# A change to a kernel

A Trainium2 kernel in raw Bass. Each change is traced through the code before it is run; then its result is given, and at the end why.

## The inputs

From the reference program:

~~~python
kernel_name = 'mk_lm_tower_d1_tok_ids256_r4_71a524'
~~~

The reference program's inputs, by name, type and shape:

~~~text
x: int32 [32, 512]
mask_BS_i0_1: int32 [32, 512]
itok_BS_0_299: int32 [32, 512]
L0_tok_skill_w: float32 [21]
L0_tok_skill_b: float32 [21]
L0_tok_att_w: float32 [21]
L0_tok_att_b: float32 [21]
L0_tok_mast_w: float32 [22]
L0_tok_mast_b: float32 [22]
L0_tok_proj_w: float32 [64, 64]
L0_tok_proj_b: float32 [64]
L0_attn_E: float32 [64, 256]
L0_attn_Dx: float32 [256, 64]
L0_attn_Dy: float32 [256, 64]
L0_ffn_gamma: float32 [64]
L0_ffn_beta: float32 [64]
L0_ffn_Wr: float32 [64, 8]
L0_ffn_br: float32 [8]
L0_ffn_W1: float32 [8, 64, 128]
L0_ffn_b1: float32 [8, 128]
L0_ffn_W2: float32 [8, 128, 64]
L0_ffn_b2: float32 [8, 64]
~~~

## The kernel

This version passes the check below. Parts that the changes do not touch are left out, as marked.

~~~python
from contextlib import ExitStack
import numpy as np
import concourse.bass as bass
from concourse import mybir
F32 = mybir.dt.float32
F16 = mybir.dt.float16
BF16 = mybir.dt.bfloat16
I32 = mybir.dt.int32
U32 = mybir.dt.uint32
ALU = mybir.AluOpType
ACT = mybir.ActivationFunctionType
AX_X = mybir.AxisListType.X
P = 128
B, S = 32, 512
C = S // P
J = B * C
D = 64
NS = 256
NK = NS // P
E = 8
HID = 128
NP = E // 2
# ... lines 23 to 25 left out
PIECES = 3
KF = NF * PIECES * PIECES
DECAY = 0.97
EPS = 1e-5
L1_EPS = 1e-12
RSQRT_SEED = float(0x5F3759DF)
OFF = [0, 512, 896, 1152]
WIDE = [S - P * sc for sc in range(C)]
CAUSAL = OFF[-1] + WIDE[-1]
GROUP = 8
NG = J // GROUP
# ... lines 37 to 40 left out
    def __init__(self, eng, sem, base=0):
        self.eng, self.sem, self.base, self.n = eng, sem, base, 0
# ... lines 43 to 45 left out
    def last(self):
        self.eng.wait_ge(self.sem, self.base + self.n)
def wait(eng, sem, value):
    if not isinstance(value, int) or value > 0:
        eng.wait_ge(sem, value)
def program(nc, x, r, skill_w, skill_b, att_w, att_b, mast_w, mast_b, proj_w, proj_b, Ea, Dx, Dy, gamma, beta,
            Wr, br, W1, b1, W2, b2, ident, masks, decays, out):
    with ExitStack() as ctx:
        def sb(name, shape, dt=F32):
            return ctx.enter_context(nc.sbuf_tensor(name, shape, dt))
        def sem(name):
            return ctx.enter_context(nc.semaphore(name))
        def scratch(name, shape, dt):
# ... lines 59 to 65 stand in the diff
        xi, ri = sb("xi", [J, P], I32), sb("ri", [J, P], I32)
        xf, rf = sb("xf", [J, P]), sb("rf", [J, P])
        ident_f, mask_sb = sb("ident_f", [P, P]), sb("mask_sb", [P, 2 * P])
        causal_f = mask_sb[:, P:2 * P]
        ident_h, ident_b = sb("ident_h", [P, P], F16), sb("ident_b", [P, P], BF16)
        upto_b = sb("upto_b", [P, P], BF16)
        dec = sb("dec", [P, 2 * C + E])
        fold_f = sb("fold_f", [P, D])
        skill_T, right_T = sb("skill_T", [P, J]), sb("right_T", [P, J])
        skill_row = sb("skill_row", [J, P], BF16)
        right_parts = sb("right_parts", [P, J, 4], BF16)
# ... lines 77 to 79 left out
        table = sb("table", [NF, D + NS])
        table_c, table_cT = sb("table_c", [NF, D]), sb("table_cT", [D, NF])
        table_m = sb("table_m", [NF, 1])
        table_p = sb("table_p", [NF, PIECES, D + NS], BF16)
# ... lines 84 to 90 stand in the diff
        bet_wide = sb("bet_wide", [D, P])
        w1_sb, w1g = sb("w1_sb", [D, E, HID]), sb("w1g", [D, E, HID])
        w1T = sb("w1T", [HID, E, D])
        w1_scale, w1_inv = sb("w1_scale", [HID, E]), sb("w1_inv", [HID, E])
        w1_p = sb("w1_p", [HID, 2, E, 2, D], F16)
        w1k = sb("w1k", [P, 2, E, HID], F16)
        b1_sb, b1T = sb("b1_sb", [E, HID]), sb("b1T", [HID, E])
        w2_sb = sb("w2_sb", [HID, E, D])
        b2_sb, b2_pair = sb("b2_sb", [NP, P]), sb("b2_pair", [P, NP])
        wr_sb, wr_g, wr_r = sb("wr_sb", [P, E]), sb("wr_g", [P, E]), sb("wr_r", [P, E])
        wr_p = sb("wr_p", [P, PIECES, E], BF16)
        br_sb = sb("br_sb", [P, E])
        attempts = sb("attempts", [P, J])
        valid, feat_t = sb("valid", [P, J]), sb("feat_t", [P, J])
        feat = sb("feat", [P, NF, J])
        feat_r = sb("feat_r", [P, NF, J])
        stat_h0 = sb("stat_h0", [P, J, 6])
        mean_h0, var_h0 = sb("mean_h0", [P, J]), sb("var_h0", [P, J])
# ... lines 109 to 115 stand in the diff
        feat_k = sb("feat_k", [P, J * P], BF16)
        same = sb("same", [P, 2, C * (S + P)], BF16)
        def over(array, at, *shape):
# ... lines 119 to 126 stand in the diff
        factor = over(same_flat, 0, 2, S)
        xs = over(parts_flat, 2 * S, NK, S)
        pm = over(parts_flat, 9 * S, CAUSAL)
        ub, ub_t = over(same_flat, 2 * S, C, D), over(same_flat, 2 * S + C * D, C, D)
        aT, a_sq, ones_d = sb("aT", [P, 2 * P]), sb("a_sq", [P, 2 * P]), sb("ones_d", [P, 2, 2])
        ys = over(parts_flat, 4 * S, NK, S)
# ... lines 133 to 139 left out
        x_p, xT = sb("x_p", [P, C, 2 * D], F16), [sb("xT_even", [P, S], F16), sb("xT_odd", [P, S], F16)]
# ... lines 141 to 144 left out
        wb = [over(skill_rows[:], E * S, NP, S), over(parts_flat, 12 * S, NP, S)]
        hid = over(skill_rows[:], 0, E, S)
        tm = over(skill_rows[:], (E + NP) * S, NP, S)
        half, acc = over(parts_flat, 6 * S, 2, S), over(parts_flat, 8 * S, S)
        o_sb = sb("o_sb", [P, C, D])
# ... lines 150 to 158 stand in the diff
        ids_ready, gammas_in, wide_beta = sem("ids_ready"), sem("gammas_in"), sem("wide_beta")
        pe_tok_T, pe_wT, pe_bias = sem("pe_tok_T"), sem("pe_wT"), sem("pe_bias")
        projT_in, pe_tab, tab_c_in, pe_tabT, tabT_in, pe_g, table_ready = (
# ... lines 162 to 175 stand in the diff
        pe_xT, pe_lg, pe_hid, pe_zz, pe_wT2, pe_fold = (
            sem("pe_xT"), sem("pe_lg"), sem("pe_hid"), sem("pe_zz"), sem("pe_wT2"), sem("pe_fold"))
        ac_off, ac_aT, ac_sq, ac_xh, ac_xT = sem("ac_off"), sem("ac_aT"), sem("ac_sq"), sem("ac_xh"), sem("ac_xT")
        ac_gelu, ac_tanh, ac_wT = sem("ac_gelu"), sem("ac_tanh"), sem("ac_wT")
# ... lines 180 to 199 left out
        def wide(ap, n):
            return ap.unsqueeze(2).to_broadcast([ap.shape[0], ap.shape[1], n])
# ... lines 202 to 208 left out
        def _(sp):
            sp.dma_start(xi[:], x.rearrange("b (c p) -> (b c) p", p=P)).then_inc(ld_x, 16)
            sp.dma_start(ri[:], r.rearrange("b (c p) -> (b c) p", p=P)).then_inc(ld_x, 16)
            sp.dma_start(ident_f[:], ident).then_inc(ld_c, 16)
            sp.dma_start(mask_sb[:], masks).then_inc(ld_c, 16)
            sp.dma_start(dec[:], decays).then_inc(ld_c, 16)
            sp.dma_start(proj_sb[:], proj_w).then_inc(ld_w, 16)
            sp.dma_start(projb[:], proj_b.unsqueeze(0)).then_inc(ld_w, 16)
            sp.wait_ge(zeroed, 1)
            sp.dma_start(s4[0:D3, 0:1], skill_w.unsqueeze(1)).then_inc(ld_w, 16)
            sp.dma_start(s4[D3:2 * D3, 1:2], att_w.unsqueeze(1)).then_inc(ld_w, 16)
            sp.dma_start(s4[2 * D3:D, 2:3], mast_w.unsqueeze(1)).then_inc(ld_w, 16)
            sp.dma_start(s4[0:D3, 3:4], skill_b.unsqueeze(1)).then_inc(ld_w, 16)
            sp.dma_start(s4[D3:2 * D3, 3:4], att_b.unsqueeze(1)).then_inc(ld_w, 16)
            sp.dma_start(s4[2 * D3:D, 3:4], mast_b.unsqueeze(1)).then_inc(ld_w, 16)
            sp.dma_start(dx_sb[:], Dx.rearrange("(k p) d -> p k d", p=P)).then_inc(ld_w, 16)
            sp.wait_ge(rows_ready, 1)
            sp.dma_start(skill_row_d, skill_row[:]).then_inc(st_rows, 16)
            sp.wait_ge(st_rows, 16)
            rows = skill_row_d.rearrange("j p -> (j p)").unsqueeze(0)
            n = J * P // 4
            for q in range(4):
                sp.dma_start(skill_rows[:, q * n:(q + 1) * n],
                             rows[:, q * n:(q + 1) * n].to_broadcast([P, n])).then_inc(ld_rows[q], 16)
            sp.wait_ge(table_ready, 1)
            sp.dma_start(table_d, table_p[:]).then_inc(st_table, 16)
            sp.wait_ge(st_table, 16)
            sp.wait_ge(table_zeroed, 1)
            for g in range(PIECES):
# ... lines 238 to 251 stand in the diff
                wait(sp, dv_x, 2 * b)
                row = factor_d[bass.ds(b, 1)].rearrange("o two t -> o (two t)")
                sp.dma_start(factor.rearrange("p two t -> p (two t)"), row.to_broadcast([P, 2 * S]))\
                  .then_inc(ld_factor, 16)
            def store(b):
                sp.wait_ge(dv_out, b + 1)
                sp.dma_start(out[bass.ds(b, 1)].rearrange("o (c p) d -> p (o c) d", p=P), o_sb[:]).then_inc(st_out, 16)
            def spread(b, side):
# ... lines 260 to 262 left out
                for n in range(2):
                    rows = w_d[side:side + 1].rearrange("o (q two) t -> o two q t", two=2)[:, n]
                    sp.dma_start(wb[side][n * D:(n + 1) * D], rows.to_broadcast([D, NP, S])).then_inc(ld_wb, 16)
            def turn(i, att, rt, done, ahead, side):
                if ahead:
                    load_factor(i + 1)
                if rt:
# ... lines 270 to 276 stand in the diff
            turn(3, True, True, False, True, 1)
            with sp.Fori(0, B // 2 - 3) as two:
                turn(2 * two + 4, True, True, True, True, 0)
                turn(2 * two + 5, True, True, True, True, 1)
# ... lines 281 to 286 left out
            sp.wait_ge(st_out, 16 * B)
        @block.gpsimd
        def _(pool):
            pool.memset(s4[:], 0.0).then_inc(zeroed, 1)
            pool.dma_start(gam2[0:D, :], gamma.unsqueeze(1)).then_inc(ld_w3, 16)
            pool.dma_start(gam2[D:P, :], gamma.unsqueeze(1)).then_inc(ld_w3, 16)
            pool.dma_start(bet[:], beta.unsqueeze(1)).then_inc(ld_w3, 16)
            pool.dma_start(wr_sb[0:D, :], Wr).then_inc(ld_w3, 16)
            pool.dma_start(wr_sb[D:P, :], Wr).then_inc(ld_w3, 16)
            pool.dma_start(br_sb[:], br.unsqueeze(0).to_broadcast([P, E])).then_inc(ld_w3, 16)
# ... lines 297 to 302 stand in the diff
                    pool.wait_ge(h0_in, NG)
                wait(pool, po_ub, b)
                pool.tensor_tensor(ub_t[:], h_of(b), wide(mean_h0[:, bass.ds(b * C, C)], D), ALU.subtract)\
                    .then_inc(po_in, 1)
            def weighted_input(b):
                wait(pool, pe_a, b)
                pool.wait_ge(po_in, b + 1)
                pool.tensor_tensor(ub[:], ub_t[:], wide(u_scale[:, bass.ds(b * C, C)], D), ALU.mult).then_inc(po_ub, 1)
            def z_scale(b):
                pool.wait_ge(dv_var_z, b + 1)
                pool.tensor_tensor(t_z[:, 3, :], t_z[:, 2, :], power[:], ALU.pow).then_inc(po_z_scale, 1)
            def centred(b):
                pool.wait_ge(dv_h, b + 1)
                wait(pool, po_xc, b)
                pool.tensor_tensor(h_scale[:], t_h[:, 2, :], power[:], ALU.pow).then_inc(po_h_scale, 1)
                pool.tensor_tensor(xc_t[:], h_of(b), wide(h_mean[:], D), ALU.subtract).then_inc(po_xt, 1)
# ... lines 319 to 321 left out
                pool.tensor_tensor(xc[:], xc_t[:], wide(h_scale[:], D), ALU.mult).then_inc(po_xc, 1)
            def centred_low(b):
                pool.wait_ge(ac_xh, b + 1)
                pool.tensor_tensor(x_p[:, :, D:2 * D], xc[:], x_p[:, :, 0:D], ALU.subtract).then_inc(po_xl, 1)
            def add_pairs(b, n):
                pool.wait_ge(dv_tm, NP * b + 2 * n + 2)
                wait(pool, po_acc, b)
                pool.tensor_tensor(half[:, n, :], tm[:, 2 * n, :], tm[:, 2 * n + 1, :], ALU.add).then_inc(po_half, 1)
            def add_halves(b):
                pool.wait_ge(po_half, 2 * b + 2)
                wait(pool, pe_fold, b)
                pool.tensor_tensor(acc[:], half[:, 0, :], half[:, 1, :], ALU.add).then_inc(po_acc, 1)
            def turn(i, att, res, rt, mlp, done, ahead, side):
# ... lines 335 to 343 left out
                    centred_input(i + 1)
                if res:
                    centred_low(i - 1)
                if ahead:
# ... lines 348 to 353 stand in the diff
            turn(1, True, True, False, False, False, True, 1)
            turn(2, True, True, True, False, False, True, 0)
            turn(3, True, True, True, True, False, True, 1)
            with pool.Fori(0, B // 2 - 3) as two:
                turn(2 * two + 4, True, True, True, True, True, True, 0)
                turn(2 * two + 5, True, True, True, True, True, True, 1)
# ... lines 360 to 364 left out
            add_pairs(B - 1, 1)
            add_halves(B - 1)
        @block.scalar
# ... lines 368 to 374 stand in the diff
            act.wait_ge(ld_c, 48)
            act.activation(tanh_g[:], dec[:, 0:C], ACT.Gelu)
            zeros = feat_parts[:].rearrange("p j n -> p (j n)").bitcast(F32).rearrange("p (a b) -> p a b", b=P)
            act.activation(zeros, ident_f[:].unsqueeze(1).to_broadcast([P, J // 2, P]), ACT.Copy, scale=0.0)\
               .then_inc(parts_zeroed, 1)
            def group(g, side):
                act.wait_ge(pe_h0, g + 1)
                act.activation(h_all[:, bass.ds(g * GROUP * D, GROUP * D)], h0_bank[side][:, :], ACT.Copy)\
                   .then_inc(h0_in, 1)
                for n in range(GROUP // 2 - 1):
                    act.wait_ge(pe_g2, (GROUP // 2) * g + n + 1)
                    for k in range(2):
                        pre = bank[2 + n][:, k * NS:(k + 1) * NS]
                        act.activation(pre, pre, ACT.Relu,
                                       accum_out=upd_sum[:, bass.ds(g * GROUP + 2 * n + k, 1)]).then_inc(sum_a, 1)
# ... lines 390 to 395 stand in the diff
                act.activation(pm[:, OFF[sc] + P:OFF[sc] + WIDE[sc]], n_bank[sc % 2][:, P:WIDE[sc]], ACT.Copy)\
                   .then_inc(ac_off, 1)
            def attn_T(b):
                act.wait_ge(pe_a, b + 1)
                wait(act, pe_y, NK * b)
                act.activation(aT[:], az[:, 0:2 * P], ACT.Copy).then_inc(ac_aT, 1)
# ... lines 402 to 404 left out
            def centred_high(b):
                act.wait_ge(po_xc, b + 1)
                wait(act, pe_xT, b)
                act.activation(x_p[:, :, 0:D], xc[:], ACT.Copy).then_inc(ac_xh, 1)
            def centred_T(b, side):
                act.wait_ge(pe_xT, b + 1)
                wait(act, pe_hid, E * (b - 1))
                act.activation(xT[side][:], ly_x, ACT.Copy).then_inc(ac_xT, 1)
            def gelu(b, e):
                if isinstance(b, int) and b + e == 0:
                    act.wait_ge(weights_in, 1)
                act.wait_ge(pe_hid, E * b + e + 1)
                wait(act, pe_zz, NP * (b - 1) + e // 2 + 1)
                act.activation(hid[:, e, :], h_bank[e % 2][:, :], ACT.Gelu, bias=b1T[:, e:e + 1],
                               scale=w1_scale[:, e:e + 1]).then_inc(ac_gelu, 1)
# ... lines 420 to 422 left out
            def weights_T(b):
                act.wait_ge(pe_wT2, b + 1)
                wait(act, st_w, 16 * b)
                wait(act, dv_tm, NP * (b - 1))
                act.activation(wT[:], ly_w[0:C * E, :], ACT.Copy).then_inc(ac_wT, 1)
            def z_copy(b):
                act.wait_ge(pe_z, b + 1)
                wait(act, dv_h, b)
                act.activation(zv_sb[:], az_zv, ACT.Copy).then_inc(ac_z, 1)
# ... lines 432 to 479 left out
        def _(dve):
            s = Steps(dve, dve_set)
            def op(instruction):
                s.done(instruction)
                s.last()
            def rsqrt(y, v, t, chain):
                chain.done(dve.tensor_scalar(y.bitcast(I32), v.bitcast(I32), -0.5, RSQRT_SEED, ALU.mult, ALU.add))
                for _ in range(3):
                    chain.last()
                    chain.done(dve.tensor_tensor(t, y, y, ALU.mult))
                    chain.last()
                    chain.done(dve.scalar_tensor_tensor(t, t, -0.5, v, ALU.mult, ALU.mult))
                    chain.last()
                    chain.done(dve.scalar_tensor_tensor(y, t, 1.5, y, ALU.add, ALU.mult))
# ... lines 494 to 510 left out
            dve.tensor_copy(ident_h[:], ident_f[:]).then_inc(ids_ready, 1)
            dve.tensor_copy(ident_b[:], ident_f[:]).then_inc(ids_ready, 1)
# ... lines 513 to 525 left out
            dve.tensor_tensor(right_parts[:, :, 3], feat_t[:], right_parts[:, :, 2], ALU.subtract).then_inc(tok_in, 1)
# ... lines 527 to 533 left out
            dve.tensor_scalar(table_c[:], table[:, 0:D], table_m[:, 0:1], None, ALU.subtract).then_inc(tab_c_in, 1)
# ... lines 535 to 543 left out
            def equal(b, side):
# ... lines 545 to 551 left out
                dve.tensor_tensor(own, own, upto_b[:].unsqueeze(1).to_broadcast([P, C, P]), ALU.mult)\
                   .then_inc(same_in, 1)
# ... lines 554 to 586 left out
            dve.nop().then_inc(feats_in, 1)
# ... lines 588 to 591 left out
            def group(g, side):
# ... lines 593 to 596 left out
                dve.wait_ge(pe_g2, (GROUP // 2) * (g + 1))
                for k in range(2):
                    at = g * GROUP + GROUP - 2 + k
                    pre = bank[5][:, k * NS:(k + 1) * NS]
                    dve.tensor_scalar(pre, pre, 0.0, None, ALU.max, ALU.add,
                                      accum_out=upd_sum[:, bass.ds(at, 1)]).then_inc(sum_v, 1)
                dve.wait_ge(h0_bn, GROUP * (g + 1))
                dve.tensor_copy(stat_h0[:, bass.ds(g * GROUP, GROUP), :], stat_g[:, side]).then_inc(h0_stats, 1)
# ... lines 605 to 609 left out
            with dve.Fori(1, NG // 2 - 1) as pair:
# ... lines 611 to 614 left out
            features(NG - 1, 1)
            group(NG - 2, 0)
            group(NG - 1, 1)
            dve.wait_ge(h0_stats, NG)
            dve.wait_ge(sum_v, 2 * NG)
            dve.wait_ge(sum_a, (GROUP - 2) * NG)
            mean(stat_h0, mean_h0[:], feat_t[:], s)
# ... lines 622 to 692 stand in the diff
                    dve.wait_ge(pe_pre, NK * b + k + 1)
                    dve.scalar_tensor_tensor(relu_b[:, k, :], n_bank[k][:, :], 0.0, factor[:, 1, :], ALU.max, ALU.mult)\
                       .then_inc(dv_relu, 1)
                for k in range(NK):
                    dve.wait_ge(dv_relu, NK * b + k + 1)
                    dve.tensor_tensor_scan(xs[:, k, :], factor[:, 0, :], relu_b[:, k, :], 0.0, ALU.mult, ALU.add)\
# ... lines 699 to 704 left out
            def finish(b):
                dve.wait_ge(pe_fold, b + 1)
                wait(dve, st_out, 16 * b)
                dve.tensor_tensor(o_sb[:], ly_y.rearrange("p (c d) -> p c d", c=C), h_of(b), ALU.add)\
# ... lines 709 to 712 left out
            def gate(b, half):
                dve.wait_ge(pe_y, 2 * b + half + 1)
# ... lines 715 to 732 left out
            def z_var(b, s):
                s.last()
                dve.scalar_tensor_tensor(t_z[:, 2, :], t_z[:, 1, :], EPS, t_z[:, 0, :], ALU.mult, ALU.add).then_inc(dv_var_z, 1)
# ... lines 736 to 740 left out
            def h_stats(b, s):
                s.last()
                dve.nop().then_inc(dv_passed, 1)
# ... lines 744 to 767 left out
            def largest(b, s):
                s.last()
                dve.nop().then_inc(dv_passed, 1)
                for c in range(C):
                    s.done(dve.max(top[:, c, :], lg[:, c, :]))
            def which(b, s):
                s.last()
                dve.tensor_tensor(gap[:], top[:, :, 0], top[:, :, 1], ALU.subtract).then_inc(dv_gap, 1)
# ... lines 776 to 791 left out
            def merge(b, s):
# ... lines 793 to 796 left out
                dve.tensor_tensor(w_flat[:, 0:C * E].rearrange("p (e c) -> p c e", c=C), pick[:, 0], pick[:, 1],
                                  ALU.add).then_inc(dv_w, 1)
            def weigh(b, q, side):
                dve.wait_ge(pe_zz, NP * b + q + 1)
# ... lines 801 to 805 left out
            def turn(i, att, res, rt, mlp, done, ahead, side):
# ... lines 807 to 826 left out
                if att:
                    diagonal(i, 2)
                if res:
# ... lines 830 to 835 stand in the diff
                    h_var(r, n)
                if rt:
                    which(t, m)
# ... lines 839 to 851 left out
                    scan(i + 1)
                if mlp:
                    weigh(k, 2, 1 - side)
# ... lines 855 to 870 stand in the diff
            turn(3, True, True, True, True, False, True, 1)
            with dve.Fori(0, B // 2 - 3) as two:
                turn(2 * two + 4, True, True, True, True, True, True, 0)
                turn(2 * two + 5, True, True, True, True, True, True, 1)
# ... lines 875 to 881 left out
        def _(pe):
            pe.wait_ge(ld_c, 48)
            pe.wait_ge(ints_f, 2)
            pe.transpose(bank[1][:, 0:P], xf[:], ident_f[:])
            pe.transpose(bank[1][:, P:2 * P], rf[:], ident_f[:]).then_inc(pe_tok_T, 1)
# ... lines 887 to 896 left out
            pe.transpose(bank[3][0:D, D:D + NF], table_c[:], ident_f[0:NF, 0:NF]).then_inc(pe_tabT, 1)
            pe.wait_ge(tabT_in, 1)
            pe.matmul(bank[3][0:NF, P:P + NS], table_cT[:], dxT[:], start=True, stop=True).then_inc(pe_g, 1)
            def count(b, side):
                pe.wait_ge(same_in, b + 1)
# ... lines 902 to 919 left out
            def group(g, side):
                pe.wait_ge(featT_in, g + 1)
                wait(pe, h0_bn, GROUP * (g - 1))
# ... lines 923 to 926 left out
                for n in range(GROUP // 2):
                    if n < GROUP // 2 - 1:
                        wait(pe, sum_a, (GROUP - 2) * g + (2 * n + 2 - (GROUP - 2)) if not isinstance(g, int) or g
                             else 0)
                    else:
                        wait(pe, sum_v, 2 * g)
                    for k in range(2):
                        last = pe.matmul(bank[2 + n][:, k * NS:(k + 1) * NS],
                                         feat_k[:, bass.ds((g * GROUP + 2 * n + k) * P, P)],
                                         table_k[:, D:D + NS], start=True, stop=True)
                    last.then_inc(pe_g2, 1)
            pe.wait_ge(feats_in, 1)
            pe.wait_ge(ld_table, 16 * PIECES * PIECES)
# ... lines 940 to 944 left out
            with pe.Fori(1, NG // 2 - 1) as pair:
                features(2 * pair + 1, 1)
                group(2 * pair, 0)
                features(2 * pair + 2, 0)
                group(2 * pair + 1, 1)
# ... lines 950 to 975 stand in the diff
                    pe.matmul(n_bank[k][:, :], table_k[:, D + k * P:D + (k + 1) * P],
                              feat_k[:, bass.ds(b * S, S)], start=True, stop=True).then_inc(pe_pre, 1)
            def scores(b, sc):
                if sc == 0:
                    pe.wait_ge(dv_x, NK * (b + 1))
# ... lines 981 to 983 left out
                for k in range(NK):
                    last = pe.matmul(n_bank[sc % 2][:, 0:WIDE[sc]], xs[:, k, sc * P:(sc + 1) * P],
                                     xs[:, k, sc * P:S], start=(k == 0), stop=(k == NK - 1))
                last.then_inc(pe_s, 1)
            def values(b):
# ... lines 989 to 995 left out
                def weights(half, sc):
                    rows = pm[:, OFF[sc]:OFF[sc] + WIDE[sc]]
# ... lines 998 to 1002 left out
                two, second = slice(0, 2 * P), slice(P, 2 * P)
                block(0, 0, two, True, False)
                block(1, 0, two, True, False)
                block(0, 1, second, False, False)
                block(1, 1, two, False, False)
# ... lines 1008 to 1010 left out
            def y_core(b):
                pe.wait_ge(ac_aT, b + 1)
                if isinstance(b, int) and b == 0:
                    pe.wait_ge(attn_w_in, 1)
                for k in range(NK):
                    for half in range(2):
                        rows = slice(half * D, (half + 1) * D)
                        last = pe.matmul(n_bank[half][:, k * 2 * P:(k + 1) * 2 * P], dyT[rows, k * P:(k + 1) * P],
                                         aT[rows, :], start=True, stop=True)
                        if k == NK - 1:
# ... lines 1021 to 1026 stand in the diff
                last.then_inc(pe_var, 1)
            def z_out(b, chunks):
                pe.wait_ge(dv_y, 2 * NK * (b + 1))
                for c in chunks:
                    for k in range(NK):
                        last = pe.matmul(az[:, c * D:(c + 1) * D], ys[:, k, c * P:(c + 1) * P], eT[:, k, :],
                                         start=(k == 0), stop=(k == NK - 1))
                if c == C - 1:
                    last.then_inc(pe_z, 1)
            def centred_T(b):
                pe.wait_ge(po_xl, b + 1)
                wait(pe, dv_w, b)
                wait(pe, ac_wT, b)
                wait(pe, dv_out, b - 2)
                for c in range(C):
                    last = pe.transpose(ly_x[:, c * P:(c + 1) * P], x_p[:, c, :], ident_h[:])
# ... lines 1043 to 1049 stand in the diff
                    last = pe.matmul(ly[:, c * n:(c + 1) * n], xT[side][:, c * P:(c + 1) * P],
# ... lines 1051 to 1056 stand in the diff
                pe.matmul(h_bank[e % 2][:, :], w1k[:, 1, e, :], xT[side][:], start=False, stop=True).then_inc(pe_hid, 1)
            def expert_out(b, q):
                pe.wait_ge(ac_gelu, E * b + 2 * q + 2)
                wait(pe, dv_tm, NP * b + q - 1)
# ... lines 1061 to 1063 left out
            def weights_T(b):
                pe.wait_ge(dv_w, b + 1)
                wait(pe, dv_out, b - 2)
                pe.transpose(ly_w, w_flat[:], ident_f[:]).then_inc(pe_wT2, 1)
            def fold(b):
                pe.wait_ge(po_acc, b + 1)
                if isinstance(b, int):
# ... lines 1071 to 1077 left out
            def turn(i, att, res, rt, mlp, done, ahead, side):
# ... lines 1079 to 1120 left out
                if att:
                    z_out(i, range(C // 2, C))
                if mlp:
                    expert_out(k, 2)
# ... lines 1125 to 1138 stand in the diff
            turn(3, True, True, True, True, False, True, 1)
            with pe.Fori(0, B // 2 - 3) as two:
                turn(2 * two + 4, True, True, True, True, True, True, 0)
                turn(2 * two + 5, True, True, True, True, True, True, 1)
# ... lines 1143 to 1151 left out
def constants():
    row, col = np.arange(P)[:, None], np.arange(P)[None, :]
    t = (np.arange(P)[:, None] + P * np.arange(C)[None, :]).astype(np.float64)
    decays = np.concatenate([DECAY ** (-1.0 - t), EPS * DECAY ** (-2.0 * t), np.tile(np.arange(E), (P, 1))], axis=1)
# ... lines 1156 to 1173 left out
~~~

## The check

Each version is built for the chip and then run in the instruction-level simulator with its race detector on. The run must end, and the outputs must be finite and agree with the reference within bounds. A version can fail by a data race, a semaphore race, a deadlock, NaN or inf, wrong values, a read of memory that it has not written, or a refusal by the build. The simulator fills memory that was never written with NaN and refuses most reads of bytes that still belong to an earlier tile. The race detector takes semaphore waits and drains, with what follows from them, as order. Queue order serves between TensorE's matmuls and transposes, except in the row-tile case below; on another engine it does not order a compute instruction's write after an earlier compute instruction's read, whatever the distance. It also counts as data races, when nothing orders them, two engines on one PSUM bank and 32-partition quadrant, reads included; two matmuls from different row tiles of one tiling mode into one bank and quadrant; and two Pool instructions in which different Q7 cores both read or both write the same 16 partitions, the cores being counted from each operand's start partition. A wait on an engine's compute instruction covers its earlier compute instructions. Most reads of SBUF or PSUM bytes last written under another tensor's name are refused, padding included.

## Change 1, to the kernel above

~~~diff
--- before.py
+++ after.py
@@ -59,7 +59,6 @@
             return nc.dram_tensor(name, shape, dt, kind="Internal").ap()
         bank = [ctx.enter_context(nc.psum_tensor(f"bank{n}", [P, 512], F32)) for n in range(8)]
         skill_row_d = scratch("skill_row_d", (J, P), BF16)
-        upd_d = scratch("upd_d", (J, 2, P), F32)
         factor_d = scratch("factor_d", (B, 2, S), F32)
         w_d = scratch("w_d", (2, E, S), F32)
         table_d = scratch("table_d", (NF, PIECES, D + NS), BF16)
@@ -84,7 +83,7 @@
         table_r = sb("table_r", [NF, D + NS])
         table_k = sb("table_k", [P, D + NS], BF16)
         dx_sb, dxT = sb("dx_sb", [P, NK, D]), sb("dxT", [D, NS])
-        dy_sb, dyT = sb("dy_sb", [P, NK, D]), sb("dyT", [P, NS])
+        dyT = sb("dyT", [P, NS])
         dy_two = sb("dy_two", [P, NK, 2, D])
         e_sb, eT, e_mean = sb("e_sb", [D, NS]), sb("eT", [P, NK, D]), sb("e_mean", [P, NK])
         gam2, bet = sb("gam2", [P, 1]), sb("bet", [D, 1])
@@ -109,7 +108,8 @@
         rstd, u_scale = sb("rstd", [P, J]), sb("u_scale", [P, J])
         newton = sb("newton", [P, J])
         stat_g = sb("stat_g", [P, 2, GROUP, 6])
-        upd_sum, upd_T = sb("upd_sum", [P, J]), sb("upd_T", [J, 2, P])
+        upd_sum = sb("upd_sum", [P, J])
+        first, power_j = sb("first", [B, P]), sb("power_j", [P, J])
         h_all = sb("h_all", [P, J * D])
         skill_rows = sb("skill_rows", [P, J * P], BF16)
         feat_parts = sb("feat_parts", [P, J, P], BF16)
@@ -119,8 +119,9 @@
             n = int(np.prod(shape))
             flat = array.bitcast(F32)[:, at:at + n]
             return flat.rearrange("p (a b) -> p a b", a=shape[0]) if len(shape) == 2 else flat
-        row_u, row_w, row_nz, row_any, row_one, row_d, row_rstd, row_zero = (
-            over(skill_rows[0:B, :], n * S, S) for n in range(8))
+        row_w, row_nz, row_any, row_one, row_d, row_zero = (over(skill_rows[0:B, :], n * S, S) for n in range(6))
+        row_past = over(skill_rows[0:B, :], 6 * S, S + 1)
+        row_u, row_rstd = bank[6][0:B, :], bank[2][0:B, :]
         parts_flat = feat_parts[:].rearrange("p j n -> p (j n)")
         same_flat = same[:].rearrange("p side n -> p (side n)")
         relu_b = over(parts_flat, 0, NK, S)
@@ -150,9 +151,11 @@
         ld_x, ld_c, ld_w, ld_w2 = sem("ld_x"), sem("ld_c"), sem("ld_w"), sem("ld_w2")
         ld_w3 = sem("ld_w3")
         ld_rows = [sem(f"ld_rows{n}") for n in range(4)]
-        ld_table, ld_row_u, ld_factor = sem("ld_table"), sem("ld_row_u"), sem("ld_factor")
-        st_rows, st_table, st_upd, st_factor, st_out = (sem("st_rows"), sem("st_table"), sem("st_upd"),
-                                                        sem("st_factor"), sem("st_out"))
+        ld_table, ld_factor = sem("ld_table"), sem("ld_factor")
+        st_rows, st_table, st_factor, st_out = sem("st_rows"), sem("st_table"), sem("st_factor"), sem("st_out")
+        pool_set, first_set, rows_set, ones_set = sem("pool_set"), sem("first_set"), sem("rows_set"), sem("ones_set")
+        pe_ed, ac_ed, pe_row, ac_row = sem("pe_ed"), sem("ac_ed"), sem("pe_row"), sem("ac_row")
+        var_in, router_in, scale_steps, pe_w1T = sem("var_in"), sem("router_in"), sem("scale_steps"), sem("pe_w1T")
         zeroed, table_zeroed, w_zeroed = sem("zeroed"), sem("table_zeroed"), sem("w_zeroed")
         st_w, ld_wb = sem("st_w"), sem("ld_wb")
         ints_f, rows_ready = sem("ints_f"), sem("rows_ready")
@@ -162,14 +165,14 @@
             sem("projT_in"), sem("pe_tab"), sem("tab_c_in"), sem("pe_tabT"), sem("tabT_in"), sem("pe_g"),
             sem("table_ready"))
         parts_in, pe_parts, weights_in = sem("parts_in"), sem("pe_parts"), sem("weights_in")
-        dve_set, attn_w_in, dy_in = sem("dve_set"), sem("attn_w_in"), sem("dy_in")
+        dve_set, attn_w_in = sem("dve_set"), sem("attn_w_in")
         tok_in = sem("tok_in")
         same_raw, same_in, pe_counts = sem("same_raw"), sem("same_in"), sem("pe_counts")
         feats_in, pe_featT, featT_in = sem("feats_in"), sem("pe_featT"), sem("featT_in")
         pe_h0, pe_g2 = sem("pe_h0"), sem("pe_g2")
         h0_in, sum_a, sum_v, h0_stats = sem("h0_in"), sem("sum_a"), sem("sum_v"), sem("h0_stats")
         h0_bn, parts_zeroed = sem("h0_bn"), sem("parts_zeroed")
-        upd_in, pe_updT, updT_in = sem("upd_in"), sem("pe_updT"), sem("updT_in")
+        upd_in, pe_updT = sem("upd_in"), sem("pe_updT")
         factors_in, scales_in = sem("factors_in"), sem("scales_in")
         pe_pre, pe_s, pe_a, pe_y, pe_var, pe_z = (sem("pe_pre"), sem("pe_s"), sem("pe_a"), sem("pe_y"), sem("pe_var"),
                                                   sem("pe_z"))
@@ -238,14 +241,9 @@
                 for piece in range(PIECES):
                     row = NF * (PIECES * g + piece)
                     sp.dma_start(table_k[row:row + NF, :], table_d[:, g, :]).then_inc(ld_table, 16)
-            sp.wait_ge(updT_in, 1)
-            sp.dma_start(upd_d, upd_T[:]).then_inc(st_upd, 16)
-            sp.wait_ge(st_upd, 16)
-            for n, row in enumerate((row_u, row_rstd)):
-                sp.dma_start(row.rearrange("b (c p) -> b c p", p=P),
-                             upd_d[:, n, :].rearrange("(b c) p -> b c p", c=C)).then_inc(ld_row_u, 16)
             sp.wait_ge(factors_in, 1)
             sp.dma_start(factor_d[:, 0, :], row_nz).then_inc(st_factor, 16)
+            sp.wait_ge(factors_in, 2)
             sp.dma_start(factor_d[:, 1, :], row_w).then_inc(st_factor, 16)
             sp.wait_ge(st_factor, 32)
             def load_factor(b):
@@ -270,7 +268,6 @@
                     spread(i - 2, side)
                 if done:
                     store(i - 4)
-            load_factor(0)
             turn(0, True, False, False, True, 0)
             turn(1, True, False, False, True, 1)
             turn(2, True, True, False, True, 0)
@@ -297,6 +294,28 @@
             pool.memset(w_flat[:], 0.0).then_inc(w_zeroed, 1)
             pool.memset(power[:], -0.5).then_inc(pool_steps, 1)
             pool.wait_ge(pool_steps, 1)
+            pool.memset(power_j[:], -0.5).then_inc(pool_set, 1)
+            pool.memset(first[:], 0.0).then_inc(pool_set, 1)
+            pool.memset(ones_d[:], 0.0).then_inc(pool_set, 1)
+            pool.wait_ge(pool_set, 3)
+            pool.memset(first[0:1, :], 1.0).then_inc(first_set, 1)
+            for top_half, cols in ((0, (0, 1)), (1, (1, 0))):
+                for n, col in enumerate(cols):
+                    pool.memset(ones_d[top_half * D:(top_half + 1) * D, n, col:col + 1], 1.0 / D).then_inc(ones_set, 1)
+            pool.wait_ge(same_in, B)
+            pool.memset(row_zero, 0.0).then_inc(rows_set, 1)
+            pool.memset(row_one[:, 0:3], DECAY / L1_EPS).then_inc(rows_set, 1)
+            pool.memset(row_past[:, 0:1], 0.0).then_inc(rows_set, 1)
+            def input_scales():
+                pool.wait_ge(var_in, 1)
+                pool.tensor_scalar(u_scale[:], var_h0[:], 1.0 + EPS, EPS * EPS, ALU.mult, ALU.add)\
+                    .then_inc(scale_steps, 1)
+                pool.wait_ge(scale_steps, 1)
+                pool.tensor_tensor(u_scale[:], u_scale[:], power_j[:], ALU.pow).then_inc(scale_steps, 1)
+                pool.wait_ge(scale_steps, 2)
+                scales = u_scale[:].rearrange("p (b c) -> p b c", c=C)
+                pool.tensor_tensor(scales, scales, dec[:, 0:C].unsqueeze(1).to_broadcast([P, B, C]), ALU.mult)\
+                    .then_inc(scales_in, 1)
             def centred_input(b):
                 if isinstance(b, int) and b == 0:
                     pool.wait_ge(scales_in, 1)
@@ -348,6 +367,7 @@
                     weighted_input(i + 1)
                 if mlp:
                     add_pairs(i - 3, 0)
+            input_scales()
             centred_input(0)
             weighted_input(0)
             turn(0, True, False, False, False, False, True, 0)
@@ -368,7 +388,8 @@
         def _(act):
             act.dma_start(w1_sb[:], W1.rearrange("e d h -> d e h")).then_inc(ld_w2, 16)
             act.dma_start(b1_sb[:], b1).then_inc(ld_w2, 16)
-            act.dma_start(dy_sb[:], Dy.rearrange("(k p) d -> p k d", p=P)).then_inc(ld_w2, 16)
+            for n in range(2):
+                act.dma_start(dy_two[:, :, n, :], Dy.rearrange("(k p) d -> p k d", p=P)).then_inc(ld_w2, 16)
             act.dma_start(e_sb[:], Ea).then_inc(ld_w2, 16)
             act.dma_start(w2_sb[:], W2.rearrange("e h d -> h e d")).then_inc(ld_w2, 16)
             act.dma_start(b2_sb[:], b2.rearrange("(q two) d -> q (two d)", two=2)).then_inc(ld_w2, 16)
@@ -390,6 +411,12 @@
             with act.Fori(0, NG // 2) as pair:
                 group(2 * pair, 0)
                 group(2 * pair + 1, 1)
+            act.wait_ge(pe_ed, 1)
+            act.activation(eT[:].rearrange("p k d -> p (k d)"), bank[5][:, P:2 * P], ACT.Copy).then_inc(ac_ed, 1)
+            act.activation(dyT[:], bank[4][:, 0:NS], ACT.Copy).then_inc(ac_ed, 1)
+            for n, rows in enumerate((bank[3], bank[7])):
+                act.wait_ge(pe_row, n + 1)
+                act.activation(factor[:, n, :], rows[:, :], ACT.Copy).then_inc(ac_row, 1)
             def off_diagonal(b, sc):
                 act.wait_ge(dv_diag, C * b + sc + 1)
                 wait(act, pe_a, b)
@@ -622,71 +649,73 @@
             s.last()
             variance(stat_h0, var_h0[:], feat_t[:], s)
             s.last()
+            dve.nop().then_inc(var_in, 1)
             op(dve.tensor_scalar(feat_t[:], var_h0[:], EPS, None, ALU.add))
             rsqrt(rstd[:], feat_t[:], newton[:], s)
             s.last()
             dve.tensor_tensor(upd_sum[:], upd_sum[:], rstd[:], ALU.mult).then_inc(upd_in, 1)
-            dve.wait_ge(pe_updT, 1)
-            dve.tensor_copy(upd_T[:].rearrange("j two p -> j (two p)"), bank[1][:, 0:2 * P]).then_inc(updT_in, 1)
             def power_of_two(scale, inverse):
                 op(dve.tensor_scalar(scale, scale, 1e-30, None, ALU.max))
                 op(dve.tensor_scalar(scale.bitcast(I32), scale.bitcast(I32), EXP_MASK, None, ALU.bitwise_and))
                 op(dve.reciprocal(inverse, scale))
-            dve.wait_ge(ld_w2, 16 * 6)
+            dve.wait_ge(ld_w2, 16 * 7)
             dve.wait_ge(ld_w3, 16 * 6)
-            op(dve.tensor_copy(dy_two[:, :, 0, :], dy_sb[:]))
-            dve.tensor_copy(dy_two[:, :, 1, :], dy_sb[:]).then_inc(dy_in, 1)
-            dve.tensor_scalar(w1g[:], w1_sb[:], gam2[0:D, 0:1], None, ALU.mult).then_inc(gammas_in, 1)
             op(dve.memset(bet_wide[:], 0.0))
             dve.tensor_scalar(bet_wide[:], bet_wide[:], bet[:, 0:1], None, ALU.add).then_inc(wide_beta, 1)
-            op(dve.tensor_scalar(wr_g[:], wr_sb[:], gam2[:, 0:1], None, ALU.mult))
-            op(dve.tensor_copy(wr_p[:, 0, :], wr_g[:]))
-            op(dve.tensor_tensor(wr_r[:], wr_g[:], wr_p[:, 0, :], ALU.subtract))
-            op(dve.tensor_copy(wr_p[:, 1, :], wr_r[:]))
-            op(dve.tensor_tensor(wr_p[:, 2, :], wr_r[:], wr_p[:, 1, :], ALU.subtract))
-            op(dve.memset(ones_d[:], 0.0))
-            for half, cols in ((0, (0, 1)), (1, (1, 0))):
-                for n, col in enumerate(cols):
-                    op(dve.memset(ones_d[half * D:(half + 1) * D, n, col:col + 1], 1.0 / D))
-            dve.wait_ge(pe_bias, 1)
-            op(dve.tensor_copy(b1T[:], bank[5][:, 16:24]))
-            op(dve.tensor_copy(b2_pair[:], bank[5][:, 24:24 + NP]))
-            op(dve.tensor_tensor(b1T[:], b1T[:], bank[5][:, 0:E], ALU.add))
-            op(dve.tensor_tensor(br_sb[:], br_sb[:], bank[5][:, E:2 * E], ALU.add))
-            op(dve.tensor_copy(eT[:].rearrange("p k d -> p (k d)"), bank[5][:, P:2 * P]))
+            grow = DECAY / L1_EPS
+            dve.wait_ge(rows_set, 3)
+            dve.wait_ge(pe_updT, 1)
+            op(dve.tensor_scalar(row_nz, row_u, 0.0, None, ALU.is_gt))
+            op(dve.tensor_tensor_scan(row_any, row_nz, row_zero, 0.0, ALU.max, ALU.add))
+            op(dve.tensor_scalar(row_w, row_u, grow, DECAY, ALU.mult, ALU.min))
+            op(dve.scalar_tensor_tensor(row_w[:, 3:S], row_any[:, 0:S - 3], DECAY, row_w[:, 3:S], ALU.mult, ALU.max))
+            op(dve.tensor_scalar(row_one[:, 3:S], row_any[:, 0:S - 3], -grow, grow, ALU.mult, ALU.add))
+            op(dve.tensor_tensor_scan(row_past[:, 1:S + 1], row_one, row_w, 0.0, ALU.mult, ALU.add))
+            op(dve.scalar_tensor_tensor(row_d, row_past[:, 0:S], DECAY, row_u, ALU.min, ALU.add))
+            op(dve.tensor_scalar(row_d, row_d, L1_EPS, None, ALU.max))
+            op(dve.reciprocal(row_w, row_d))
+            op(dve.tensor_scalar(row_nz, row_w, DECAY, None, ALU.mult))
+            dve.nop().then_inc(factors_in, 1)
+            dve.wait_ge(pe_updT, 2)
+            dve.tensor_tensor(row_w, row_w, row_rstd, ALU.mult).then_inc(factors_in, 1)
+            dve.tensor_scalar(w1g[:], w1_sb[:], gam2[0:D, 0:1], None, ALU.mult).then_inc(gammas_in, 1)
+            dve.wait_ge(ac_ed, 2)
             op(dve.tensor_reduce(e_mean[:], eT[:], AX_X, ALU.add))
             op(dve.tensor_scalar(e_mean[:], e_mean[:], 1.0 / D, None, ALU.mult))
             op(dve.tensor_tensor(eT[:], eT[:], wide(e_mean[:], D), ALU.subtract))
-            op(dve.tensor_copy(dyT[:], bank[4][:, 0:NS]))
             dve.nop().then_inc(attn_w_in, 1)
-            grow = DECAY / L1_EPS
-            op(dve.memset(row_zero, 0.0))
-            op(dve.memset(row_one, 0.0))
-            op(dve.memset(row_d[:, 0:1], 0.0))
-            dve.wait_ge(ld_row_u, 32)
-            op(dve.tensor_scalar(row_w, row_u, 1.0 / L1_EPS, 1.0, ALU.mult, ALU.min))
-            op(dve.tensor_scalar(row_nz, row_u, 0.0, None, ALU.is_gt))
-            op(dve.tensor_tensor_scan(row_any, row_nz, row_zero, 0.0, ALU.max, ALU.add))
-            op(dve.tensor_copy(row_one[:, 3:S], row_any[:, 0:S - 3]))
-            op(dve.tensor_tensor(row_w, row_w, row_one, ALU.max))
-            op(dve.tensor_scalar(row_one, row_one, -grow, grow, ALU.mult, ALU.add))
-            op(dve.tensor_tensor_scan(row_any, row_one, row_w, 0.0, ALU.mult, ALU.add))
-            op(dve.tensor_scalar(row_d[:, 1:S], row_any[:, 0:S - 1], 1.0, DECAY, ALU.min, ALU.mult))
-            op(dve.tensor_tensor(row_d, row_d, row_u, ALU.add))
-            op(dve.tensor_scalar(row_d, row_d, L1_EPS, None, ALU.max))
-            op(dve.reciprocal(row_w, row_d))
-            op(dve.tensor_scalar(row_nz, row_w, DECAY, None, ALU.mult))
-            dve.tensor_tensor(row_w, row_w, row_rstd, ALU.mult).then_inc(factors_in, 1)
-            w1T_ps = bank[6][:, :].rearrange("h (e d) -> h e d", e=E)
-            op(dve.tensor_reduce(w1_scale[:], w1T_ps, AX_X, ALU.max, apply_absolute_value=True))
-            power_of_two(w1_scale[:], w1_inv[:])
-            op(dve.tensor_tensor(w1T[:], w1T_ps, wide(w1_inv[:], D), ALU.mult))
-            op(dve.tensor_copy(w1_p[:, 0, :, 0, :], w1T[:]))
-            op(dve.tensor_copy(w1_p[:, 0, :, 1, :], w1T[:]))
-            op(dve.tensor_tensor(w1_p[:, 1, :, 0, :], w1T[:], w1_p[:, 0, :, 0, :], ALU.subtract))
-            dve.tensor_copy(w1_p[:, 1, :, 1, :], w1_p[:, 1, :, 0, :]).then_inc(parts_in, 1)
+            def router_weights():
+                op(dve.tensor_scalar(wr_g[:], wr_sb[:], gam2[:, 0:1], None, ALU.mult))
+                op(dve.tensor_copy(wr_p[:, 0, :], wr_g[:]))
+                op(dve.tensor_tensor(wr_r[:], wr_g[:], wr_p[:, 0, :], ALU.subtract))
+                op(dve.tensor_copy(wr_p[:, 1, :], wr_r[:]))
+                op(dve.tensor_tensor(wr_p[:, 2, :], wr_r[:], wr_p[:, 1, :], ALU.subtract))
+                dve.wait_ge(pe_bias, 1)
+                op(dve.tensor_copy(b1T[:], bank[5][:, 16:24]))
+                op(dve.tensor_copy(b2_pair[:], bank[5][:, 24:24 + NP]))
+                op(dve.tensor_tensor(b1T[:], b1T[:], bank[5][:, 0:E], ALU.add))
+                op(dve.tensor_tensor(br_sb[:], br_sb[:], bank[5][:, E:2 * E], ALU.add))
+                dve.nop().then_inc(router_in, 1)
+            def expert_parts():
+                dve.wait_ge(pe_w1T, 1)
+                w1T_ps = bank[6][:, :].rearrange("h (e d) -> h e d", e=E)
+                op(dve.tensor_reduce(w1_scale[:], w1T_ps, AX_X, ALU.max, apply_absolute_value=True))
+                power_of_two(w1_scale[:], w1_inv[:])
+                op(dve.tensor_tensor(w1T[:], w1T_ps, wide(w1_inv[:], D), ALU.mult))
+                op(dve.tensor_copy(w1_p[:, 0, :, 0, :], w1T[:]))
+                op(dve.tensor_copy(w1_p[:, 0, :, 1, :], w1T[:]))
+                op(dve.tensor_tensor(w1_p[:, 1, :, 0, :], w1T[:], w1_p[:, 0, :, 0, :], ALU.subtract))
+                dve.tensor_copy(w1_p[:, 1, :, 1, :], w1_p[:, 1, :, 0, :]).then_inc(parts_in, 1)
+            def expert_weights():
+                dve.wait_ge(pe_parts, 1)
+                op(dve.tensor_copy(w1k[:, 0].rearrange("p e h -> p (e h)"), bank[2][:, :].bitcast(F16)))
+                dve.tensor_copy(w1k[:, 1].rearrange("p e h -> p (e h)"), bank[4][:, :].bitcast(F16))\
+                   .then_inc(weights_in, 1)
             def scan(b):
-                dve.wait_ge(ld_factor, 16 * (b + 1))
+                if isinstance(b, int) and b == 0:
+                    dve.wait_ge(ac_row, 2)
+                else:
+                    dve.wait_ge(ld_factor, 16 * b)
                 wait(dve, pe_s, C * b)
                 wait(dve, dv_y, 2 * NK * b)
                 for k in range(NK):
@@ -830,6 +859,12 @@
                     h_stats(r, n)
                 if att:
                     diagonal(i, 3)
+                if isinstance(i, int) and i == 0:
+                    router_weights()
+                if isinstance(i, int) and i == 1:
+                    expert_parts()
+                if isinstance(i, int) and i == 2:
+                    expert_weights()
                 if res:
                     h_halves(r, n)
                     h_parts(r, n)
@@ -855,16 +890,6 @@
                     weigh(k, 3, 1 - side)
                 assert n.n in (0, N_RES) and m.n in (0, N_MLP), (n.n, m.n)
             scan(0)
-            op(dve.tensor_scalar(feat_t[:], var_h0[:], 1.0 + EPS, EPS * EPS, ALU.mult, ALU.add))
-            rsqrt(u_scale[:], feat_t[:], newton[:], s)
-            s.last()
-            op(dve.tensor_tensor(u_scale[:].rearrange("p (b c) -> p b c", c=C),
-                                 u_scale[:].rearrange("p (b c) -> p b c", c=C),
-                                 dec[:, 0:C].unsqueeze(1).to_broadcast([P, B, C]), ALU.mult))
-            dve.nop().then_inc(scales_in, 1)
-            dve.wait_ge(pe_parts, 1)
-            op(dve.tensor_copy(w1k[:, 0].rearrange("p e h -> p (e h)"), bank[2][:, :].bitcast(F16)))
-            dve.tensor_copy(w1k[:, 1].rearrange("p e h -> p (e h)"), bank[3][:, :].bitcast(F16)).then_inc(weights_in, 1)
             turn(0, True, False, False, False, False, True, 0)
             turn(1, True, True, False, False, False, True, 1)
             turn(2, True, True, True, False, False, True, 0)
@@ -950,26 +975,47 @@
             features(NG - 1, 1)
             group(NG - 2, 0)
             group(NG - 1, 1)
-            pe.wait_ge(upd_in, 1)
-            pe.transpose(bank[1][:, 0:P], upd_sum[:], ident_f[:])
-            pe.transpose(bank[1][:, P:2 * P], rstd[:], ident_f[:]).then_inc(pe_updT, 1)
-            pe.wait_ge(ld_w2, 16 * 6)
-            pe.wait_ge(ld_w3, 16 * 6)
-            pe.wait_ge(wide_beta, 1)
-            for e in range(E):
-                pe.matmul(bank[5][:, e:e + 1], w1_sb[:, e, :], bet[:], start=True, stop=True)
-            pe.matmul(bank[5][:, E:2 * E], bet_wide[:], wr_sb[0:D, :], start=True, stop=True)
-            pe.transpose(bank[5][:, 16:24], b1_sb[:], ident_f[0:E, 0:E])
-            pe.transpose(bank[5][:, 24:24 + NP], b2_sb[:], ident_f[0:NP, 0:NP])
+            pe.wait_ge(ld_w2, 16 * 7)
+            pe.wait_ge(sum_a, (GROUP - 2) * NG)
+            pe.wait_ge(sum_v, 2 * NG)
             for k in range(NK):
                 pe.transpose(bank[5][:, P + k * D:P + (k + 1) * D], e_sb[:, k * P:(k + 1) * P], ident_f[0:D, 0:D])
-            pe.wait_ge(dy_in, 1)
             for k in range(NK):
-                pe.transpose(bank[4][:, k * P:(k + 1) * P], dy_two[:, k].rearrange("p two d -> p (two d)"), ident_f[:])
-            pe.wait_ge(gammas_in, 1)
-            for e in range(E):
-                last = pe.transpose(bank[6][:, e * D:(e + 1) * D], w1g[:, e, :], ident_f[0:D, 0:D])
-            last.then_inc(pe_bias, 1)
+                last = pe.transpose(bank[4][:, k * P:(k + 1) * P], dy_two[:, k].rearrange("p two d -> p (two d)"),
+                                    ident_f[:])
+            last.then_inc(pe_ed, 1)
+            pe.wait_ge(upd_in, 1)
+            for values_t, rows in ((upd_sum, row_u), (rstd, row_rstd)):
+                for c in range(C):
+                    last = pe.transpose(rows[:, c * P:(c + 1) * P], values_t[:].rearrange("p (b c) -> p c b", c=C)[:, c],
+                                        ident_f[:])
+                last.then_inc(pe_updT, 1)
+            def biases():
+                pe.wait_ge(ld_w3, 16 * 6)
+                for e in range(E):
+                    pe.matmul(bank[5][:, e:e + 1], w1_sb[:, e, :], bet[:], start=True, stop=True)
+                pe.wait_ge(wide_beta, 1)
+                pe.matmul(bank[5][:, E:2 * E], bet_wide[:], wr_sb[0:D, :], start=True, stop=True)
+                pe.transpose(bank[5][:, 16:24], b1_sb[:], ident_f[0:E, 0:E])
+                pe.transpose(bank[5][:, 24:24 + NP], b2_sb[:], ident_f[0:NP, 0:NP]).then_inc(pe_bias, 1)
+            def first_factor():
+                pe.wait_ge(first_set, 1)
+                pe.wait_ge(factors_in, 1)
+                pe.matmul(bank[3][:, :], first[:], row_nz, start=True, stop=True).then_inc(pe_row, 1)
+                pe.wait_ge(factors_in, 2)
+                pe.matmul(bank[7][:, :], first[:], row_w, start=True, stop=True).then_inc(pe_row, 1)
+            def expert_T():
+                pe.wait_ge(gammas_in, 1)
+                for e in range(E):
+                    last = pe.transpose(bank[6][:, e * D:(e + 1) * D], w1g[:, e, :], ident_f[0:D, 0:D])
+                last.then_inc(pe_w1T, 1)
+            def expert_parts_T():
+                pe.wait_ge(parts_in, 1)
+                for part, target in enumerate((bank[2], bank[4])):
+                    for e in range(E):
+                        last = pe.transpose(target[:, :].bitcast(F16)[:, e * P:(e + 1) * P],
+                                            w1_p[:, part, e].rearrange("h u d -> h (u d)"), ident_h[:])
+                last.then_inc(pe_parts, 1)
             def update(b):
                 for k in range(NK):
                     wait(pe, dv_y, 2 * NK * b + NK * (k - 1))
@@ -1021,6 +1067,8 @@
                             last.then_inc(pe_y, 1)
             def attn_var(b):
                 pe.wait_ge(ac_sq, b + 1)
+                if isinstance(b, int) and b == 0:
+                    pe.wait_ge(ones_set, 4)
                 for n in range(2):
                     last = pe.matmul(az[:, C * D + 2 * n:C * D + 2 * n + 2], a_sq[:, n * P:(n + 1) * P], ones_d[:, n, :],
                                      start=True, stop=True)
@@ -1043,7 +1091,7 @@
                 last.then_inc(pe_xT, 1)
             def logits(b, side):
                 if isinstance(b, int) and b == 0:
-                    pe.wait_ge(weights_in, 1)
+                    pe.wait_ge(router_in, 1)
                 pe.wait_ge(ac_xT, b + 1)
                 n = PIECES * E
                 for c in range(C):
@@ -1051,6 +1099,8 @@
                                      wr_p[:].rearrange("p k e -> p (k e)"), start=True, stop=True)
                 last.then_inc(pe_lg, 1)
             def hidden(b, e, side):
+                if isinstance(b, int) and b + e == 0:
+                    pe.wait_ge(weights_in, 1)
                 pe.wait_ge(ac_xT, b + 1)
                 wait(pe, ac_gelu, E * b + e - 1)
                 pe.matmul(h_bank[e % 2][:, :], w1k[:, 0, e, :], xT[side][:], start=True, stop=False)
@@ -1125,14 +1175,12 @@
                     expert_out(k, 3)
                 if res:
                     logits(r, 1 - side)
-            pe.wait_ge(updT_in, 1)
+                if isinstance(i, int) and i == 1:
+                    expert_parts_T()
             update(0)
-            pe.wait_ge(parts_in, 1)
-            for part in range(2):
-                for e in range(E):
-                    last = pe.transpose(bank[2 + part][:, :].bitcast(F16)[:, e * P:(e + 1) * P],
-                                        w1_p[:, part, e].rearrange("h u d -> h (u d)"), ident_h[:])
-            last.then_inc(pe_parts, 1)
+            biases()
+            first_factor()
+            expert_T()
             turn(0, True, False, False, False, False, True, 0)
             turn(1, True, True, False, False, False, True, 1)
             turn(2, True, True, True, False, False, True, 0)
~~~

### Trace

1. The hunks in order.
- `upd_d`, `dy_sb` and `upd_T` are removed. `first` [32,128] and `power_j` [128,128] are added.
- `row_*` are re-laid over `skill_rows[0:B]`, and `row_past` is new (S+1 floats at 6S). `row_u` becomes `bank[6][0:32]` and `row_rstd` becomes `bank[2][0:32]`.
- Semaphores `ld_row_u`, `st_upd`, `dy_in` and `updT_in` go, and twelve new ones come.
- SP: the round trip through `upd_d` goes, a wait `factors_in >= 2` is added, and `load_factor(0)` goes.
- Pool: memsets of `power_j`, `first`, `ones_d`, `row_zero`, `row_one` and `row_past`, plus `input_scales()`.
- ACT: Dy is loaded twice into `dy_two`. Copies `bank[5]`→`eT`, `bank[4]`→`dyT`, `bank[3]`/`bank[7]`→`factor` are added.
- DVE: `var_in` is added and the row recurrence is rewritten on PSUM inputs. The router and expert preparation moves into turns 0, 1 and 2. `scan` has new waits.
- PE: `pe_ed` transposes into banks 5 and 4, row transposes into banks 6 and 2, then `biases`, `first_factor`, `expert_T` and `expert_parts_T`. The waits in `attn_var`, `logits` and `hidden` change, and `wait_ge(updT_in, 1)` goes.

2. `ld_w2` count. The DMAs are w1, b1, dy_two twice, e, w2 and b2, which is 7, so 112. Both `wait_ge(ld_w2, 16 * 7)` lines ask for the full count.

3. Layout. `skill_rows` holds 128·128 bf16 = 8192 floats per partition, and `row_past` spans floats 3072 to 3584, inside that. Pool's three memsets follow `pool.wait_ge(same_in, B)`, and DVE reads them after `wait_ge(rows_set, 3)`. The body of `equal`, where `skill_rows` may be read, is partly left out.

4. Written before read? `row_one[:, 0:3]` comes from Pool and `[:, 3:S]` from DVE. `row_past[:, 0:1]` comes from Pool and `[:, 1:S+1]` from the scan. `first` and `ones_d` are zeroed, then `wait_ge(pool_set, 3)` precedes the partial memsets. PE waits `first_set >= 1` and `ones_set >= 4`, and four memsets increment `ones_set`. Every read has a writer.

5. Operand legality. `scalar_tensor_tensor(row_d, row_past[:, 0:S], DECAY, row_u, ...)` and `tensor_tensor(row_w, row_w, row_rstd, ...)` each take one PSUM tensor input. The Trainium skill, "PSUM — Partial Sum Buffer", allows VectorE at most one. Pool's new operands are all SBUF. The DMAs still read `row_nz` and `row_w`, both SBUF. The row transposes take [128,32] and write [32,128] fp32, and four of them fill 512 columns. No refusal shows.

6. Arithmetic. With grow = DECAY/L1_EPS:
- Old: w = max(min(u/ε, 1), one), a = grow·(1 − one), state = a·state + w, d = DECAY·min(state_prev, 1) + u.
- New: w' = max(min(u·grow, DECAY), DECAY·any) = DECAY·w, with the same a (grow in columns 0 to 2). So state' = DECAY·state and d = min(state'_prev, DECAY) + u.
These agree. Row b, column c·128+p receives `upd_sum[p, b·4+c]`, the same token order as before. The `first` matmul picks row 0 and spreads it over 128 partitions, which is what `load_factor(0)` did.

7. `ld_factor`. Loads now start at b=1. `scan(1)` needs 16 after one load, `scan(16)` needs 256 after 16 loads, and `scan(31)` needs 496 after 31 loads. `load_factor(1)` waits `dv_x >= 2`, which follows `scan(0)`, itself behind `ac_row >= 2`. The DMA overwrite of `factor` is therefore ordered after ACT's writes.

8. Is there a deadlock in the prologue? `upd_in` → `pe_updT` 1, 2 → `factors_in` 1, 2 → `pe_row` 1, 2 → `ac_row` 2 → `scan(0)`. `wide_beta` is raised before DVE waits on `pe_updT`, and `ac_ed` depends only on `pe_ed`. `router_in` (turn 0) precedes `logits(0)` in turn 1, and `pe_parts` (end of PE turn 1) precedes `expert_weights` (DVE turn 2). The printed lines form no cycle.

9. The `pe_ed` transposes against earlier users. Bank 4 was last touched by ACT's Relu (n=2), and `pe.wait_ge(sum_a, 6·16 = 96)` closes it. Bank 5 was last touched by DVE's `tensor_scalar`, and `pe.wait_ge(sum_v, 32)` closes it. Bank 2 for `row_rstd` is covered by the same `sum_a` wait. `expert_T` writes bank 6 after `gammas_in`, raised by a DVE instruction later than all reads of `row_u`.

10. Bank 5 after `pe_ed`. ACT runs:
`act.wait_ge(pe_ed, 1)`
`act.activation(eT..., bank[5][:, P:2 * P], ACT.Copy).then_inc(ac_ed, 1)`
PE continues from `last.then_inc(pe_ed, 1)` through these steps:
- `wait_ge(upd_in, 1)`, then eight transposes.
- `update(0)`, whose waits are `dv_y` at −2 and 0, both dropped by `wait`.
- `biases()`: `wait_ge(ld_w3, 96)`, then `pe.matmul(bank[5][:, e:e + 1], ...)` for e = 0 to 7, on all 128 partitions.
Does any of these waits follow ACT's read? `ld_w3` counts DMAs only. `upd_in` comes from DVE after `h0_stats`, `sum_v` and `sum_a >= 96`, and those ACT increments precede the `eT` copy in ACT's stream. `wide_beta` is waited only after the eight matmuls, and DVE raises it before its `wait_ge(ac_ed, 2)`. The diff prints nothing else between the row transposes and `biases()`, and PE never waits on `ac_ed` there.

11. Do different columns help? The writes are at columns 0 to 27 and the read is at 128 to 255, over all four quadrants. The Trainium skill, "PSUM — Partial Sum Buffer", states that two engines on one bank and quadrant collide even at disjoint columns, and the check counts such a pair as a race. In the passing version DVE read these columns only after `pe_bias`, once all bank 5 writes were done. Splitting off `pe_ed` removed that order. The long rsqrt chain before `upd_in` makes ACT likely to finish first, but it is not an ordering. This is an unordered ACT read against a PE write on bank 5.

12. Remaining places. The banks behind `n_bank`, `h0_bank`, `h_bank`, `az` and `ly` are defined in lines left out. So `update(0)` without `updT_in`, `first_factor` on banks 3 and 7, and `expert_parts_T` on banks 2 and 4 in turn 1 cannot be checked against them. `input_scales` chains its three steps through `scale_steps` and reads `var_h0` after `var_in`, a nop that follows `s.last()`. `gelu(0, 0)` reads `b1T` after `weights_in`, raised later on DVE than `router_weights`.

13. Forecast. The counts, the values and the first writes hold, and no build refusal or deadlock shows in the printed lines. The missing order between ACT's copy out of `bank[5][:, P:2 * P]` and the `biases()` matmuls into `bank[5][:, e:e + 1]` exists on every schedule and falls in the prologue. It ranks ahead of any possible conflict on the unseen bank names in turns 1 and 2. The run should stop on a PSUM bank data race.

Verdict before the run: it fails with a data race (chance of passing: 6 in 100).

### Result

The version failed with a data race.

~~~text
RaceCondition: Serialization hazard (Pool instruction with Q7 core 0 writing SBUF partitions 64-79 then Pool instruction with Q7 core 4 writing SBUF partitions 64-79): the earlier instruction is Pool instruction #21 and engine Pool is only synchronized with Pool instructions through #16 when the current instruction issues; two Q7 cores both reading, or both writing, the same 16 SBUF partitions at the same time can corrupt data and hang the Pool engine (seen on trn2 hardware). Make the Pool engine wait for the earlier instruction's completion before it issues the current one.
Earlier instruction:
I-228 :  PL Memset out=[dt.float32@ones_d_set+258:[[4, 64], [1, 1]]] mode=Const constant=1015021568  update:S[ones_set]++1
Current instruction:
I-234 :  PL TensorScalarPtr wait:S[var_in]>=1 out=[dt.float32@u_scale_set:[[128, 128], [1, 128]]] in=[dt.float32@var_h0_set:[[128, 128], [1, 128]], 1.00001, 0.00000000010000000000000002] op0=AluOpType.mult reverse0=False op1=AluOpType.add reverse1=False apply_transpose=False is_tensor_scalar_addr=False is_scalar_tensor_tensor=False is_tensor_tensor_scan=False negate_second_output=False  update:S[scale_steps]++1
~~~

## Trying a fix

The earlier instruction is the `ones_d` memset at offset 258 = 64·4 + 2: partition 64, `n` = 1, `col` = 0, the loop's last. Its operand starts at partition 64, so core 0 writes 64-79. The current instruction, the `u_scale` `tensor_scalar` in `input_scales`, starts at partition 0, so core 4 writes 64-79. Its wait, `var_in`, comes from DVE and covers none of the memsets that raise `ones_set`; #16 is likely the last that `pool_set` covers. The change's new loop set this off. Pool has to wait for all four increments; directly after the loop protects every later full-width instruction. Missing likewise is the wait between ACT's read of `bank[5]` and `biases()`, which step 10 found; waiting there for both `ac_ed` copies closes it.

~~~diff
--- before.py
+++ after.py
@@ -303,4 +303,5 @@
                 for n, col in enumerate(cols):
                     pool.memset(ones_d[top_half * D:(top_half + 1) * D, n, col:col + 1], 1.0 / D).then_inc(ones_set, 1)
+            pool.wait_ge(ones_set, 4)
             pool.wait_ge(same_in, B)
             pool.memset(row_zero, 0.0).then_inc(rows_set, 1)
@@ -992,4 +993,5 @@
                 last.then_inc(pe_updT, 1)
             def biases():
+                pe.wait_ge(ac_ed, 2)
                 pe.wait_ge(ld_w3, 16 * 6)
                 for e in range(E):
~~~

Exactly four memsets raise `ones_set`, so Pool's wait covers both that start at partition 64 before `u_scale` is written. `ac_ed` reaches 2 after ACT's two copies, which need only `pe_ed`, raised earlier on PE; neither wait closes a cycle. The main remaining risk is a bank conflict hidden so far: banks 2, 4 and 6 stay in use into turns 1 and 2, and several bank names are defined in left-out lines. Chance of passing: 77 in 100.

The patched version passed the check.

The run confirms that the patched version builds, ends and passes; it was not run on a chip. The Pool wait cures the reported fault by waiting for real completions. The `ac_ed` wait was not tested alone, so its need is unproven by a run. A count of 1 would cover the `bank[5]` read; 2 also holds `biases()` back for the `dyT` copy, an overlap given up. No part of the change is taken back, and the printed lines show no other place to mend.

## Why change 1 failed

The deciding rule comes from the check: different Q7 cores, counted from each operand's start partition, may not both write the same 16 partitions unordered. In the passing kernel the `ones_d` memsets ran on DVE inside `op`, so no such Pool pair existed. On trn2 such a meeting can corrupt data and hang the engine, as the message says; whether the two meet depends on timing.

The trace in hindsight. The trace reached the outcome by a wrong cause. Steps 10 and 11 decided it, on the bank 5 pair. Step 13 is false in "should stop on a PSUM bank data race": the Pool pair comes first, since I-234 waits for `var_in`, raised before the `upd_in` that precedes `biases()`. Steps 4 and 12 examined both instructions but never compared their start partitions. The bank 5 fault is likely real (not run alone); the patched version lacks it, through `pe.wait_ge(ac_ed, 2)`. Steps 3 and 12 rested on left-out lines; the patched version's pass settles those doubts for the simulator alone. The counts 112, 96, 32 and 496 recount correctly.

To carry over. When work moves onto Pool, list each operand's start partition. Where two Pool instructions both write, or both read, the same partitions from different starts, look for a wait that orders the later one after the earlier one's completion, even if the tensors differ.
